# RoPE rotation in the projection slots: half-swap moved from ScalarE copies into VectorE multiplies that read PSUM directly

A Trainium2 kernel in raw Bass, reviewed for correctness before it was run.

## The reference

~~~python
import numpy as np
import jax
import jax.numpy as jnp
def _softmax(x, axis=-1):
    return jax.nn.softmax(x, axis=axis)
def _gelu(x):
    return jax.nn.gelu(x, approximate=True)
def _silu(x):
    return jax.nn.silu(x)
def _sigmoid(x):
    return jax.nn.sigmoid(x)
def _layernorm(x, axis=-1, eps=1e-05):
    m = jnp.mean(x, axis=axis, keepdims=True)
    v = jnp.var(x, axis=axis, keepdims=True)
    return (x - m) / jnp.sqrt(v + eps)
def _scatter_add(tgt, idx, src, axis=0):
    return tgt.at[idx].add(src)
def _segment_sum(src, seg, n):
    return jax.ops.segment_sum(src, seg, n)
kernel_name = 'mk_xattn_ffn_d1_seqx_r8_3e4707'
def setup_inputs(seed: int=0):
    np.random.seed(seed)
    _w = jnp.asarray
    def _rec_inputs():
        import jax
        import jax.numpy as jnp
        _rk = jax.random.key(seed)
        x = -0.0003929 + 0.9999 * jax.random.normal(jax.random.fold_in(_rk, 1), (32, 64, 512), jnp.float32)
        _lenS = 64 - jax.random.randint(jax.random.fold_in(_rk, 7), (32,), 0, max(1, 64 // 4) + 1, jnp.int32)
        _lenS2 = 64 - jax.random.randint(jax.random.fold_in(_rk, 8), (32,), 0, max(1, 64 // 4) + 1, jnp.int32)
        _ctx_4096P = jax.random.normal(jax.random.fold_in(_rk, 11), (32, 16, 512), jnp.float32)
        _ctx_4096c = jax.random.dirichlet(jax.random.fold_in(_rk, 511), 0.3 * jnp.ones((16,), jnp.float32), (32, 64))
        _ctx_4096t = jnp.einsum('bsk,bkd->bsd', _ctx_4096c, _ctx_4096P)
        _ctx_4096t = _ctx_4096t * jax.lax.rsqrt(jnp.mean(jnp.square(_ctx_4096t)) + 1e-12) * 0.953939
        ctx_4096 = 2.81802e-05 + 1.00001 * (_ctx_4096t + 0.3 * jax.random.normal(jax.random.fold_in(_rk, 611), (32, 64, 512), jnp.float32))
        pos_BxS2 = jnp.broadcast_to(jnp.arange(64, dtype=jnp.int32), (32, 64))
        _validS = jnp.arange(64)[None, :] < _lenS[:, None]
        _validS2 = jnp.arange(64)[None, :] < _lenS2[:, None]
        _causal = jnp.tril(jnp.ones((64, 64), dtype=bool))
        mask_BxSxS2_ik0 = jnp.where(jnp.broadcast_to(_validS2[:, None, :], (32, 64, 64)), 0, 1).astype(jnp.int32)
        return (x, ctx_4096, pos_BxS2, mask_BxSxS2_ik0)
    x, ctx_4096, pos_BxS2, mask_BxSxS2_ik0 = _rec_inputs()
    def _L0_xattn_setup():
        import jax, jax.numpy as jnp
        import numpy as np
        B, S, E = (2, 256, 512)
        H, KVH, D = (32, 8, 128)
        GROUPS = H // KVH
        MAX_POS = 512
        ROPE_THETA = 10000.0
        def _rope_tables(max_pos, dim, theta):
            inv_freq = 1.0 / theta ** (jnp.arange(0, dim, 2, dtype=jnp.float32) / dim)
            t = jnp.arange(max_pos, dtype=jnp.float32)
            freqs = jnp.einsum('i,j->ij', t, inv_freq)
            emb = jnp.concatenate([freqs, freqs], axis=-1)
            return (jnp.cos(emb), jnp.sin(emb))
        def _rotate_half(x):
            x1, x2 = (x[..., :x.shape[-1] // 2], x[..., x.shape[-1] // 2:])
            return jnp.concatenate([-x2, x1], axis=-1)
        key = jax.random.key(seed)
        ks = jax.random.split(key, 8)
        scale_w = 1.0 / np.sqrt(E)
        query = jax.random.normal(ks[0], (B, S, E), dtype=jnp.float32)
        k_in = jax.random.normal(ks[1], (B, S, E), dtype=jnp.float32)
        v_in = jax.random.normal(ks[2], (B, S, E), dtype=jnp.float32)
        position_ids = jnp.broadcast_to(jnp.arange(S, dtype=jnp.int64), (B, S))
        src_mask = jnp.tril(jnp.ones((S, S), dtype=jnp.int32))
        src_mask = jnp.broadcast_to(src_mask, (B, S, S))
        Wq = jax.random.normal(ks[3], (E, H * D), dtype=jnp.float32) * scale_w
        Wk = jax.random.normal(ks[4], (E, KVH * D), dtype=jnp.float32) * scale_w
        Wv = jax.random.normal(ks[5], (E, KVH * D), dtype=jnp.float32) * scale_w
        Wo = jax.random.normal(ks[6], (H * D, E), dtype=jnp.float32) * scale_w
        return {'query': query, 'key': k_in, 'value': v_in, 'position_ids': position_ids, 'src_mask': src_mask, 'Wq': Wq, 'Wk': Wk, 'Wv': Wv, 'Wo': Wo}
    _L0_xattn_all = _L0_xattn_setup()
    _L0_xattn_in = {k: v for k, v in _L0_xattn_all.items() if k in ('Wq', 'Wk', 'Wv', 'Wo')}
    del _L0_xattn_all
    def _L0_ffn_setup():
        import jax, jax.numpy as jnp
        import numpy as np
        @jax.custom_vjp
        def ste_sign(w):
            return jnp.sign(w)
        def _ste_fwd(w):
            return (jnp.sign(w), w)
        def _ste_bwd(w, g):
            mask = ((w > -1) & (w < 1)).astype(g.dtype)
            return (g * mask,)
        ste_sign.defvjp(_ste_fwd, _ste_bwd)
        key = jax.random.key(seed)
        k = jax.random.split(key, 6)
        B, S, H, O, E = (4, 256, 512, 512, 8)
        return {'x': jax.random.normal(k[0], (B, S, H), dtype=jnp.float32), 'weight': jax.random.normal(k[1], (O, H), dtype=jnp.float32) * 0.02, 'bias': jax.random.normal(k[2], (O,), dtype=jnp.float32) * 0.02, 'gate_w': jax.random.normal(k[3], (E, H), dtype=jnp.float32) * 0.02, 'in_channel_scale': jax.random.normal(k[4], (E, H), dtype=jnp.float32), 'out_channel_scale': jax.random.normal(k[5], (E, O), dtype=jnp.float32)}
    _L0_ffn_all = _L0_ffn_setup()
    _L0_ffn_in = {k: v for k, v in _L0_ffn_all.items() if k in ('weight', 'bias', 'gate_w', 'in_channel_scale', 'out_channel_scale')}
    del _L0_ffn_all
    return {'x': x, 'ctx_4096': ctx_4096, 'pos_BxS2': pos_BxS2, 'mask_BxSxS2_ik0': mask_BxSxS2_ik0, 'L0_xattn_Wq': _L0_xattn_in['Wq'], 'L0_xattn_Wk': _L0_xattn_in['Wk'], 'L0_xattn_Wv': _L0_xattn_in['Wv'], 'L0_xattn_Wo': _L0_xattn_in['Wo'], 'L0_ffn_weight': _L0_ffn_in['weight'], 'L0_ffn_bias': _L0_ffn_in['bias'], 'L0_ffn_gate_w': _L0_ffn_in['gate_w'], 'L0_ffn_in_channel_scale': _L0_ffn_in['in_channel_scale'], 'L0_ffn_out_channel_scale': _L0_ffn_in['out_channel_scale']}
def reference(x, ctx_4096, pos_BxS2, mask_BxSxS2_ik0, L0_xattn_Wq, L0_xattn_Wk, L0_xattn_Wv, L0_xattn_Wo, L0_ffn_weight, L0_ffn_bias, L0_ffn_gate_w, L0_ffn_in_channel_scale, L0_ffn_out_channel_scale):
    import jax
    import jax.numpy as jnp
    def _L0_xattn_ref(query, key, value, position_ids, src_mask, Wq, Wk, Wv, Wo):
        import jax, jax.numpy as jnp
        import numpy as np
        B, S, E = (2, 256, 512)
        H, KVH, D = (32, 8, 128)
        GROUPS = H // KVH
        MAX_POS = 512
        ROPE_THETA = 10000.0
        def _rope_tables(max_pos, dim, theta):
            inv_freq = 1.0 / theta ** (jnp.arange(0, dim, 2, dtype=jnp.float32) / dim)
            t = jnp.arange(max_pos, dtype=jnp.float32)
            freqs = jnp.einsum('i,j->ij', t, inv_freq)
            emb = jnp.concatenate([freqs, freqs], axis=-1)
            return (jnp.cos(emb), jnp.sin(emb))
        def _rotate_half(x):
            x1, x2 = (x[..., :x.shape[-1] // 2], x[..., x.shape[-1] // 2:])
            return jnp.concatenate([-x2, x1], axis=-1)
        nb, q_len, _ = query.shape
        q = (query @ Wq).reshape(nb, q_len, H, D).transpose(0, 2, 1, 3)
        k = (key @ Wk).reshape(nb, q_len, KVH, D).transpose(0, 2, 1, 3)
        v = (value @ Wv).reshape(nb, q_len, KVH, D).transpose(0, 2, 1, 3)
        cos_t, sin_t = _rope_tables(MAX_POS, D, ROPE_THETA)
        cos = cos_t[position_ids][:, None]
        sin = sin_t[position_ids][:, None]
        q = q * cos + _rotate_half(q) * sin
        k = k * cos + _rotate_half(k) * sin
        k = jnp.repeat(k, GROUPS, axis=1)
        v = jnp.repeat(v, GROUPS, axis=1)
        scores = jnp.einsum('bhqd,bhkd->bhqk', q, k) / jnp.sqrt(jnp.float32(D))
        mask = src_mask[:, None]
        scores = jnp.where(mask == 0, jnp.float32(-1000000000.0), scores)
        attn = jax.nn.softmax(scores, axis=-1)
        x = jnp.einsum('bhqk,bhkd->bhqd', attn, v)
        x = x.transpose(0, 2, 1, 3).reshape(nb, q_len, H * D)
        return x @ Wo
    def _L0_ffn_ref(x, weight, bias, gate_w, in_channel_scale, out_channel_scale):
        import jax, jax.numpy as jnp
        import numpy as np
        @jax.custom_vjp
        def ste_sign(w):
            return jnp.sign(w)
        def _ste_fwd(w):
            return (jnp.sign(w), w)
        def _ste_bwd(w, g):
            mask = ((w > -1) & (w < 1)).astype(g.dtype)
            return (g * mask,)
        ste_sign.defvjp(_ste_fwd, _ste_bwd)
        B, S, H = x.shape
        xf = x.reshape(-1, H)
        router_logits = xf @ gate_w.T
        routing = jax.nn.softmax(router_logits.astype(jnp.float32), axis=1).astype(x.dtype)
        in_scale = routing @ in_channel_scale
        out_scale = routing @ out_channel_scale
        wb = ste_sign(weight)
        out = xf * in_scale @ wb.T * out_scale + bias
        return out.reshape(B, S, -1)
    x = x + _L0_xattn_ref(_layernorm(x, axis=-1), ctx_4096, ctx_4096, pos_BxS2, mask_BxSxS2_ik0, L0_xattn_Wq, L0_xattn_Wk, L0_xattn_Wv, L0_xattn_Wo)
    x = x + _L0_ffn_ref(_layernorm(x, axis=-1), L0_ffn_weight, L0_ffn_bias, L0_ffn_gate_w, L0_ffn_in_channel_scale, L0_ffn_out_channel_scale)
    return x
_drawn_inputs = setup_inputs
def setup_inputs(seed=0):
    import zlib
    import numpy as np
    out = dict(_drawn_inputs(seed))
    spreads = {}
    factors = {'L0_ffn_bias': 8.0}
    for name, (base, spread) in spreads.items():
        noise = np.random.default_rng([zlib.crc32(name.encode()), seed]).standard_normal(out[name].shape)
        drawn = base * np.exp(spread * noise) if base else spread * noise
        out[name] = jnp.asarray(drawn.astype(out[name].dtype))
    for name, factor in factors.items():
        out[name] = (out[name] * factor).astype(out[name].dtype)
    return out
~~~

## The kernel before

This version passed the check below.

Parts that the change does not touch are left out, as marked.

~~~python
import concourse.bass as bass
from concourse import mybir
from contextlib import ExitStack
F32 = mybir.dt.float32
F32R = mybir.dt.float32r
I32 = mybir.dt.int32
ALU = mybir.AluOpType
ACT = mybir.ActivationFunctionType
AX = mybir.AxisListType
def attention_ffn(nc, x, ctx_in, pos, mask, wq, wk, wv, wo, ffn_w, ffn_bias, gate_w, in_scale, out_scale,
                  rope, out):
    B, S, E = x.shape
    D = 128
    H, KVH = wq.shape[1] // D, wk.shape[1] // D
    HG = H // KVH
    NE = gate_w.shape[0]
    MAXPOS = rope.shape[0]
    P = 128
    EC = E // P
    QT = 4
    TILES = B * S // P
    PAIRS = TILES // QT
    BT = PAIRS * P
    SLOTS = QT * KVH
    KQ = 1 + HG
    PROJ = KQ + 1
    CH = PROJ + HG
    RING = 5
    WRING = 3
    TJ = 2
    DUOS = PAIRS // 2
    ROOT_SCALE = float(D) ** -0.25
    MASKED = -1.0e9
    EPS = 1e-5
    STREAM = [0, 1, 2, 3, 6, 4, 7, 5, 8, 9]
    PLACE = [STREAM.index(c) for c in range(CH)]
# ... lines 37 to 45 left out
    with stack:
        def sb(name, shape, dt=F32):
            return stack.enter_context(nc.sbuf_tensor(name, shape, dt))
        def sem(name):
            return stack.enter_context(nc.semaphore(name))
# ... lines 51 to 95 left out
        chunk = [stack.enter_context(nc.psum_tensor(f"chunk{i}", [P, 512], F32)) for i in range(3)]
        sc_ps, tr_ps, aux = (stack.enter_context(nc.psum_tensor(n, [P, 512], F32)) for n in ("sc_ps", "tr_ps", "aux"))
        o_both = stack.enter_context(nc.psum_tensor("o_ps", [P, 2, 512], F32))
        o_ps = [o_both[:, i, :] for i in range(2)]
        C_BANK, X_BANK = [aux, sc_ps, tr_ps, o_ps[0]], [chunk[0], chunk[2], o_ps[1], aux]
        ROWS_BANK, SGN_BANK, GATE_BANK = [sc_ps, tr_ps], [sc_ps, tr_ps, o_ps[0], aux], o_ps[1]
# ... lines 102 to 110 left out
                             rmax[:, :], rsum[:, :], rrec[:, :], xs_hi[:, :], xs_lo[:, :], y[:, :])
        at_end = [FfnBuffers(s_stat[:, p, :], s_mv[:, p, :], s_var[:, p:p + 1], s_rstd[:, p:p + 1],
                             [aux, sc_ps, tr_ps, o_ps[0]][p][:, :], raw[:, p, :], four_tiles[:, p, :],
                             swp[:, 0, bass.ts(p, P)], cT_hi[:, p, 0:P], rows[:, 32 * p:32 * p + NE],
                             rows[:, P + 4 * p:P + 4 * p + 1], rows[:, P + 4 * p + 1:P + 4 * p + 2],
                             rows[:, P + 4 * p + 2:P + 4 * p + 3],
                             xT_hi[:, p, 0:E], xT_lo[:, p, 0:E],
                             (cosT if p < 2 else sinT)[:, bass.ts(p % 2, E)]) for p in range(PAIRS)]
        OUT_BANK = [0, 1, 2, 0]
        PROJ_BANK = [1, 2, 0, 1, 2, 1]
        raw_in = [sem(f"raw_in{r}") for r in range(RING)]
        x_in, c_in, rows_in, mask_in, res_in = (sem(n) for n in ("x_in", "c_in", "rows_in", "mask_in", "res_in"))
        pos_in, gate_in, fw_in, sc_in, bias_in = (sem(n) for n in ("pos_in", "gate_in", "fw_in", "sc_in", "bias_in"))
        out_done = sem("out_done")
        c_first_in, x_first_in = ([sem(f"{n}{p}") for p in range(PAIRS)] for n in ("c_first_in", "x_first_in"))
        pos_first_ok, rows_first_in, route_ok = sem("pos_first_ok"), sem("rows_first_in"), sem("route_ok")
        waits_passed, ident_ok, zeros_ok, consts = (sem(n) for n in ("waits_passed", "ident_ok", "zeros_ok", "consts"))
        pos1, pos2, gate_tr, gate_ok = (sem(n) for n in ("pos1", "pos2", "gate_tr", "gate_ok"))
        fw_neg, fw_sgn, fw_tr, fw_ok, sc_hi, sc_lo = (sem(n) for n in ("fw_neg", "fw_sgn", "fw_tr", "fw_ok", "sc_hi", "sc_lo"))
        wsplit_hi, wsplit_lo = sem("wsplit_hi"), sem("wsplit_lo")
        proj_done, outproj_done = sem("proj_done"), sem("outproj_done")
        swapped, cos_done, sin_done, roped = sem("swapped"), sem("cos_done"), sem("sin_done"), sem("roped")
        vT_ok, v_tr, v_h, v_ok = sem("vT_ok"), sem("v_tr"), sem("v_h"), sem("v_ok")
        scores_done, masked, maxed = sem("scores_done"), sem("masked"), sem("maxed")
        exped, recd, probs_ok = sem("exped"), sem("recd"), sem("probs_ok")
        probs_tr, pT_h, pT_l = sem("probs_tr"), sem("pT_h"), sem("pT_l")
        pv_done, o_hi, o_lo, added, fill_ok = (sem(n) for n in ("pv_done", "o_hi", "o_lo", "added", "fill_ok"))
        pos_ok, rows_tr, rope_ok = sem("pos_ok"), sem("rows_tr"), sem("rope_ok")
        x_st1, x_st2, x_st3, x_st4, xn_ok = (sem(n) for n in ("x_st1", "x_st2", "x_st3", "x_st4", "xn_ok"))
        x_tr, x_hi, x_lo, c_tr, c_hi, c_lo = (sem(n) for n in ("x_tr", "x_hi", "x_lo", "c_tr", "c_hi", "c_lo"))
        f_st1, f_st2, f_st3, f_st4, fn_ok = (sem(n) for n in ("f_st1", "f_st2", "f_st3", "f_st4", "fn_ok"))
        fn_tr, fn_T, lg_done, rm_ok, re_ok, rr_ok = (sem(n) for n in ("fn_tr", "fn_T", "lg_done", "rm_ok", "re_ok", "rr_ok"))
        rt_ok, rt_tr, rt_hi, rt_lo = (sem(n) for n in ("rt_ok", "rt_tr", "rt_hi", "rt_lo"))
        isc_done, xs_ok, xs_h, xs_l, osc_done, osc_ok = (sem(n) for n in ("isc_done", "xs_ok", "xs_h", "xs_l", "osc_done", "osc_ok"))
        f_done, biased, y_mul, y_ok = (sem(n) for n in ("f_done", "biased", "y_mul", "y_ok"))
        LAST_STEPS = 8
        block = stack.enter_context(nc.Block())
        class Slot:
            def __init__(self, q, g, ffn, intake, residual=False):
                self.q, self.g = q, g
                self.U = q * KVH + g
                n = self.U if isinstance(self.U, int) else None
                self.number = n
                self.proj = n is None or n < SLOTS
                self.attn = n is None or 1 <= n <= SLOTS
                self.wo = n is None or n >= 2
                self.first_attn, self.first_proj = n == 1, n == 0
                self.first_wo = n == 2
                self.after_last = n == SLOTS + 1
# ... lines 160 to 218 left out
        def _(sp):
# ... lines 220 to 224 left out
            def load_weights(s):
                for n in range(CH):
# ... lines 227 to 240 left out
                    else:
                        sp.dma_start(raw[:, r, :], wo[bass.ts(grp * HG + (c - PROJ), D), :]).then_inc(raw_in[r], 16)
            def load_mask(q):
                for h in range(2):
# ... lines 245 to 276 left out
        def _(pool):
            def gather_rows(dst, positions):
                return nc.gpsimd.indirect_dma_start(dst, None, rope, bass.IndirectOffsetOnAxis(ap=positions, axis=0))
            nc.gpsimd.memset(ident[:, :], 0.0).then_inc(ident_ok, 1)
            pool.wait_ge(ident_ok, 1)
            nc.gpsimd.affine_select(out=ident[:, :], in_=ident[:, :], compare_op=ALU.not_equal, fill=1.0,
                                    base=0, pattern=[[-1, P]], channel_multiplier=1).then_inc(ident_ok, 1)
            nc.gpsimd.memset(half[:, :], -0.5).then_inc(consts, 1)
            wait_alone(pool, pos_first_ok, 1)
            for p in range(PAIRS):
                gather_rows(rows_first[:, p, :], pos_first[:, p:p + 1]).then_inc(rows_first_in, 16)
            for zeros in (gate_raw[:, :], in_raw[:, :], out_raw, route[:, :]):
                nc.gpsimd.memset(zeros, 0.0).then_inc(zeros_ok, 1)
            pool.wait_ge(consts, 1)
            pool.wait_ge(x_st3, PAIRS)
            nc.gpsimd.tensor_tensor(s_rstd[:, :], s_var[:, :], half[:, :], ALU.pow).then_inc(x_st4, PAIRS)
            def split_lo(s, n):
                c = STREAM[n] if s.proj else PROJ + n
                pool.wait_ge(wsplit_hi, s.U * CH + n + 1)
                if c < PROJ:
                    hi, lo = flat(w_hi[:, c % WRING, :, :]), flat(w_lo[:, c % WRING, :, :])
                else:
                    hi, lo = wo_hi[:, c - PROJ, :], wo_lo[:, c - PROJ, :]
                nc.gpsimd.tensor_tensor(lo, raw[:, n % RING, :], hi.bitcast(F32), ALU.subtract).then_inc(wsplit_lo, 1)
            def rope_sum(s, j):
                pool.wait_ge(sin_done, s.U * KQ + j + 1)
                dst, by_batch = rope_out(j)
                nc.gpsimd.tensor_tensor(dst, dst, by_batch(swp[:, j % 2, :]), ALU.add).then_inc(roped, 1)
            def gather(t):
                wait_alone(pool, pos_ok, t + 1)
                gather_rows(rows[:, :], pos_one[:, :]).then_inc(rows_in, 16)
            def x_root(t):
                pool.wait_ge(x_st3, t + 1)
                nc.gpsimd.tensor_tensor(x_rstd[:, :], x_var[:, :], half[:, 0:1], ALU.pow).then_inc(x_st4, 1)
            def f_root(f, b):
                pool.wait_ge(f_st3, f + 1)
                nc.gpsimd.tensor_tensor(b.rstd, b.var, half[:, 0:1], ALU.pow).then_inc(f_st4, 1)
            def add_bias(f, place):
                pool.wait_ge(fn_ok, f + 1)
                nc.gpsimd.tensor_tensor(row(acc, place), row(acc, place), bias_b[:, :], ALU.add).then_inc(biased, 1)
            def xs_lo_split(f, b):
                pool.wait_ge(xs_h, f + 1)
                nc.gpsimd.tensor_tensor(b.xs_lo, b.tile_T, b.xs_hi.bitcast(F32), ALU.subtract).then_inc(xs_l, 1)
            def add_residual(f, place, b):
                wait_alone(pool, y_mul, f + 1)
                nc.gpsimd.tensor_tensor(b.y, b.y, row(acc, place), ALU.add).then_inc(y_ok, 1)
            def slot(s):
                t, f, residual = jobs_of(s)
# ... lines 325 to 327 left out
                if s.ffn:
                    f_root(f[0], in_slot)
                if s.proj:
                    for n in range(3):
                        split_lo(s, n)
# ... lines 333 to 337 left out
                if s.first_proj:
                    wait_alone(pool, rows_tr, PAIRS)
                    nc.gpsimd.memset(scores[:, :, :], MASKED).then_inc(fill_ok, 1)
                if s.proj:
# ... lines 342 to 356 left out
                if s.number == 1:
                    pool.wait_ge(bias_in, 16)
                if s.new_mask:
                    wait_alone(pool, exped, s.U * DUOS)
                    nc.gpsimd.memset(scores[:, :, :], MASKED).then_inc(fill_ok, 1)
                if s.number == SLOTS:
                    for n in range(HG):
                        split_lo(s, n)
            def last_step(s, step, p):
                f, place, b = last_tile(p)
                if step == 0 and p == 0:
                    wait_alone(pool, roped, SLOTS * KQ)
                    nc.gpsimd.memset(swp[:, 0, :], 0.0).then_inc(route_ok, 1)
                if step == 0:
                    f_root(f, b)
# ... lines 372 to 379 left out
        def _(act):
            def copy(dst, src):
                return nc.scalar.activation(dst, src, ACT.Copy)
            def scaled(dst, src):
                return nc.scalar.activation(dst, src, ACT.Copy, scale=ROOT_SCALE)
            def split_hi(s, n):
# ... lines 386 to 388 left out
                if c < PROJ:
                    if not (s.first_proj and c < WRING):
                        act.wait_ge(proj_done, s.U * PROJ + c - WRING + 1)
                    hi = flat(w_hi[:, c % WRING, :, :])
                else:
                    if s.wo:
                        act.wait_ge(outproj_done, (s.U - 1) * PAIRS)
                    hi = wo_hi[:, c - PROJ, :]
                copy(hi, raw[:, r, :]).then_inc(wsplit_hi, 1)
            def v_in_rows(s):
                act.wait_ge(v_tr, s.U)
                if not s.first_attn:
                    act.wait_ge(pv_done, (s.U - 1) * DUOS)
                copy(flat2(v_hi), tr_ps[:, :]).then_inc(v_h, 1)
            def exp_duo(s, d):
                n = (s.U - 1) * DUOS + d
                act.wait_ge(maxed, n + 1)
                if not s.first_attn:
                    act.wait_ge(probs_tr, n - 1)
                for k in range(8):
                    last = nc.scalar.activation(probs[:, d, bass.ts(k, S)], scores[:, 2 * d + k // 4, bass.ts(k % 4, S)], ACT.Exp,
                                                bias=neg_max[:, d, k:k + 1], accum_out=ssum[:, d, k:k + 1])
                last.then_inc(exped, 1)
            def pT_hi_split(s, d):
                n = (s.U - 1) * DUOS + d
                act.wait_ge(probs_tr, n + 1)
                if not (s.first_attn and d == 0):
                    act.wait_ge(pv_done, n)
                copy(flat2(pT_hi), tr_ps[:, :]).then_inc(pT_h, 1)
            def out_hi(s, p):
                act.wait_ge(pv_done, (s.U - 1) * DUOS + p // 2 + 1)
                if not s.first_attn:
                    act.wait_ge(outproj_done, (s.U - 2) * PAIRS + p + 1)
                copy(oT_hi[:, p, :, :].rearrange("p h (b s) -> p b h s", b=2), heads_of_o(p)).then_inc(o_hi, 1)
            def swap(s, j):
                bank = chunk[PROJ_BANK[j]]
                act.wait_ge(proj_done, s.U * PROJ + j + 1)
                if j >= 2:
                    act.wait_ge(roped, s.U * KQ + j - 1)
                elif not s.first_proj:
                    act.wait_ge(roped, s.U * KQ - j)
                b = swp[:, j % 2, :]
                copy(b[0:D // 2, :], bank[D // 2:D, :])
                copy(b[D // 2:D, :], bank[0:D // 2, :]).then_inc(swapped, 1)
            def v_out(s):
                act.wait_ge(proj_done, (s.U + 1) * PROJ)
                if s.first_proj:
                    act.wait_ge(sc_lo, 2)
                else:
                    act.wait_ge(v_tr, s.U)
                copy(vT[:, :], chunk[PROJ_BANK[PROJ - 1]][:, :]).then_inc(vT_ok, 1)
            def c_split(t, place):
                act.wait_ge(c_tr, t + 1)
                copy(cT_hi[:, :, span(place * P, P)], by_chunk(aux)).then_inc(c_hi, 1)
            def rope_tables(t, place):
                act.wait_ge(rows_tr, t + 1)
                scaled(cosT[:, span(place * P, P)], aux[:, 0:P])
                scaled(sinT[:, span(place * P, P)], aux[:, P:2 * P]).then_inc(rope_ok, 1)
            def x_split(t, place):
                act.wait_ge(x_tr, t + 1)
                copy(xT_hi[:, :, span(place * P, P)], by_chunk(aux)).then_inc(x_hi, 1)
            def f_transposed(f, b):
                act.wait_ge(fn_tr, f + 1)
                copy(b.tile_T, b.bank).then_inc(fn_T, 1)
            def router_exp(f, b):
                act.wait_ge(rm_ok, f + 1)
                nc.scalar.activation(b.rexp, b.bank[:, 0:NE], ACT.Exp, bias=b.rmax, accum_out=b.rsum).then_inc(re_ok, 1)
            def route_hi(f, b):
                act.wait_ge(rt_tr, f + 1)
                copy(b.routeT, b.bank[:, 0:P]).then_inc(rt_hi, 1)
            def xs_split(f, b):
                act.wait_ge(xs_ok, f + 1)
                copy(b.xs_hi, b.tile_T).then_inc(xs_h, 1)
            def out_scales(f, b):
                act.wait_ge(osc_done, f + 1)
                if b is in_slot:
                    act.wait_ge(out_done, 16 * (f + 1))
                copy(b.y, b.bank).then_inc(osc_ok, 1)
            def store(f, b):
                act.wait_ge(y_ok, f + 1)
# ... lines 469 to 471 left out
            def slot(s):
                t, f, residual = jobs_of(s)
                if s.attn:
                    v_in_rows(s)
                if s.proj and not s.first_proj:
                    split_hi(s, 0)
                    split_hi(s, 1)
                if s.intake:
                    c_split(*t)
                if s.attn:
                    exp_duo(s, 0)
                if s.proj:
                    split_hi(s, 2)
                if s.intake:
                    rope_tables(*t)
                if s.ffn:
                    f_transposed(f[0], in_slot)
                if s.attn:
                    exp_duo(s, 1)
                if s.intake:
                    x_split(*t)
                if s.attn:
                    pT_hi_split(s, 0)
                if s.ffn:
                    router_exp(f[0], in_slot)
                if s.proj:
                    swap(s, 0)
                if s.attn:
                    pT_hi_split(s, 1)
                if s.number == SLOTS:
                    for n in range(HG):
                        split_hi(s, n)
                if s.proj:
                    split_hi(s, 3)
                    split_hi(s, 4)
                if s.attn:
                    out_hi(s, 0)
                    out_hi(s, 1)
                if s.proj:
                    swap(s, 1)
                if s.ffn:
                    route_hi(f[0], in_slot)
                if s.proj:
                    split_hi(s, 5)
                    split_hi(s, 6)
                if s.attn:
                    out_hi(s, 2)
                    out_hi(s, 3)
                if s.proj:
                    swap(s, 2)
                    split_hi(s, 7)
                if s.first_proj:
                    ffn_constants()
                if s.ffn:
                    xs_split(f[0], in_slot)
                    out_scales(f[0], in_slot)
                if s.proj:
                    swap(s, 3)
                    split_hi(s, 8)
                    split_hi(s, 9)
                if s.proj:
                    swap(s, 4)
                    v_out(s)
                if s.ffn:
                    store(f[0], in_slot)
                if s.residual:
                    load_residual(*residual)
            def last_step(s, step, p):
                f, _, b = last_tile(p)
                piece = [None, f_transposed, router_exp, route_hi, xs_split, out_scales, None, store][step]
                if piece:
                    piece(f, b)
            def ffn_constants():
                act.wait_ge(gate_tr, 1)
                copy(gateT[:, :, :], by_chunk(GATE_BANK)[:, :, 0:NE]).then_inc(gate_ok, 1)
                act.wait_ge(sc_in, 16 * 6)
                copy(in_sc[:, :], in_raw[:, :]).then_inc(sc_hi, 1)
                copy(out_sc[:, :], out_raw).then_inc(sc_hi, 1)
                for c in range(EC):
                    act.wait_ge(fw_tr, c + 1)
                    copy(sgnT[:, c, :], SGN_BANK[c][:, :]).then_inc(fw_ok, 1)
            def first_quarter():
                for p in range(PAIRS):
                    act.wait_ge(c_tr, p + 1)
                    copy(cT_hi[:, :, bass.ts(p, P)], by_chunk(C_BANK[p])).then_inc(c_hi, 1)
                split_hi(first_slot, 0)
                for p in range(PAIRS):
                    act.wait_ge(x_tr, p + 1)
                    copy(xT_hi[:, :, bass.ts(p, P)], by_chunk(X_BANK[p])).then_inc(x_hi, 1)
                split_hi(first_slot, 1)
                for i in range(PAIRS // 2):
                    act.wait_ge(rows_tr, 2 * i + 2)
                    scaled(cosT[:, bass.ts(i, 2 * P)], ROWS_BANK[i][:, 0:2 * P])
                    scaled(sinT[:, bass.ts(i, 2 * P)], ROWS_BANK[i][:, 2 * P:4 * P]).then_inc(rope_ok, 2)
            for p in range(PAIRS):
                nc.scalar.dma_start(acc[:, p, :], row_of(x_t, p)).then_inc(x_first_in[p], 16)
# ... lines 568 to 573 left out
        def _(dve):
            def lo_of(dst, src, hi):
                return nc.vector.tensor_tensor(dst, src, hi.bitcast(F32), ALU.subtract)
            def add_out(s, p):
                dve.wait_ge(outproj_done, (s.U - 2) * PAIRS + p + 1)
                a = row(acc, s.wo_side * PAIRS + p)
                nc.vector.tensor_tensor(a, chunk[OUT_BANK[p]][:, :], a, ALU.add).then_inc(added, 1)
            def soft_a(s, d):
                n = (s.U - 1) * DUOS + d
# ... lines 583 to 594 left out
            def soft_b(s, d):
                n = (s.U - 1) * DUOS + d
                e = probs[:, d, :].rearrange("p (k t) -> p k t", t=S)
                dve.wait_ge(exped, n + 1)
                nc.vector.reciprocal(srec[:, d, :], ssum[:, d, :]).then_inc(recd, 1)
                dve.wait_ge(recd, n + 1)
                nc.vector.tensor_tensor(e, e, srec[:, d, :].unsqueeze(2).to_broadcast([P, 8, S]),
                                        ALU.mult).then_inc(probs_ok, 1)
            def v_lo_split(s):
                dve.wait_ge(v_h, s.U)
                lo_of(flat2(v_lo), tr_ps[:, :],
                      flat2(v_hi)).then_inc(v_ok, 1)
            def pT_lo_split(s, d):
                dve.wait_ge(pT_h, (s.U - 1) * DUOS + d + 1)
                lo_of(flat2(pT_lo), tr_ps[:, :], flat2(pT_hi)).then_inc(pT_l, 1)
            def out_lo(s, p):
                dve.wait_ge(o_hi, (s.U - 1) * PAIRS + p // 2 * 2 + 2)
                lo_of(oT_lo[:, p, :, :].rearrange("p h (b s) -> p b h s", b=2), heads_of_o(p),
                      oT_hi[:, p, :, :].rearrange("p h (b s) -> p b h s", b=2)).then_inc(o_lo, 1)
            def rotate(s, j):
                k = j % 2
                here = span(s.side * BT, BT)
                dst, by_batch = rope_out(j)
                if s.attn and j == 0:
                    dve.wait_ge(scores_done, s.U * DUOS)
                dve.wait_ge(swapped, s.U * KQ + j + 1)
                nc.vector.tensor_tensor(dst, by_batch(chunk[PROJ_BANK[j]][:, :]), by_batch(cosT[:, here]), ALU.mult).then_inc(cos_done, 1)
                nc.vector.tensor_tensor(swp[:, k, :], swp[:, k, :], sinT[:, here], ALU.mult).then_inc(sin_done, 1)
            def pick_positions(t):
                dve.wait_ge(rows_tr, t)
                nc.vector.tensor_scalar(pos_one[:, :], pos_f[:, one(t)], 0.0, float(MAXPOS - 1), ALU.max, ALU.min).then_inc(pos_ok, 1)
            def tile_stats(src, stat, mv, var, st1, st2, st3, n):
                nc.vector.bn_stats(stat, src).then_inc(st1, 1)
                wait_alone(dve, st1, n + 1)
                nc.vector.bn_aggr(mv, stat).then_inc(st2, 1)
                dve.wait_ge(st2, n + 1)
                nc.vector.tensor_scalar(var, mv[:, 1:2], EPS, None, ALU.add).then_inc(st3, 1)
            def x_stats(t):
                dve.wait_ge(x_in, 16 * (t - PAIRS + 1))
                tile_stats(x_tile[:, :], x_stat[:, :], x_mv[:, :], x_var[:, :], x_st1, x_st2, x_st3, t)
            def x_norm(t):
                dve.wait_ge(x_st4, t + 1)
                nc.vector.tensor_scalar(x_tile[:, :], x_tile[:, :], x_mv[:, 0:1], x_rstd[:, :],
                                        ALU.subtract, ALU.mult).then_inc(xn_ok, 1)
            def c_lo_split(t, place):
                dve.wait_ge(c_hi, t + 1)
                lo_of(cT_lo[:, :, span(place * P, P)], by_chunk(aux), cT_hi[:, :, span(place * P, P)]).then_inc(c_lo, 1)
            def x_lo_split(t, place):
                dve.wait_ge(x_hi, t + 1)
# ... lines 644 to 646 left out
            def f_norm(f, place, b):
                dve.wait_ge(f_st4, f + 1)
                nc.vector.tensor_scalar(b.tile, row(acc, place), b.mv[:, 0:1], b.rstd,
                                        ALU.subtract, ALU.mult).then_inc(fn_ok, 1)
            def router_max(f, b):
                dve.wait_ge(lg_done, f + 1)
                nc.vector.tensor_reduce(b.rmax, b.bank[:, 0:NE], AX.X, ALU.max, negate=True).then_inc(rm_ok, 1)
            def routing(f, b):
                dve.wait_ge(re_ok, f + 1)
                nc.vector.reciprocal(b.rrec, b.rsum).then_inc(rr_ok, 1)
                dve.wait_ge(rr_ok, f + 1)
                nc.vector.tensor_scalar(b.route[:, 0:96].rearrange("p (a n) -> p a n", n=32)[:, :, 0:NE],
                                        b.rexp.unsqueeze(1).to_broadcast([P, 3, NE]), b.rrec, None,
                                        ALU.mult).then_inc(rt_ok, 1)
            def route_lo(f, b):
                dve.wait_ge(rt_hi, f + 1)
                lo_of(b.routeT[64:96, :], b.bank[64:96, 0:P], b.routeT[64:96, :]).then_inc(rt_lo, 1)
            def scale_in(f, b):
                dve.wait_ge(isc_done, f + 1)
                nc.vector.tensor_tensor(b.tile_T, b.bank, b.tile_T, ALU.mult).then_inc(xs_ok, 1)
            def finish(f, b):
                dve.wait_ge(f_done, f + 1)
                dve.wait_ge(osc_ok, f + 1)
                nc.vector.tensor_tensor(b.y, b.bank, b.y, ALU.mult).then_inc(y_mul, 1)
            def slot(s):
                t, f, residual = jobs_of(s)
# ... lines 673 to 756 left out
            def first_positions():
                dve.wait_ge(pos_in, 16)
                nc.vector.tensor_copy(pos_f[:, :], pos_i[:, :]).then_inc(pos1, 1)
                dve.wait_ge(pos1, 1)
                nc.vector.tensor_scalar(pos_w[:, :], pos_f[:, :], 0.0, float(MAXPOS), ALU.is_lt, ALU.mult).then_inc(pos2, 1)
                dve.wait_ge(pos2, 1)
                nc.vector.tensor_tensor(pos_f[:, :], pos_f[:, :], pos_w[:, :], ALU.add).then_inc(pos1, 1)
                dve.wait_ge(pos1, 2)
                nc.vector.tensor_scalar(pos_first[:, :], pos_f[:, 0:PAIRS], 0.0, float(MAXPOS - 1),
                                        ALU.max, ALU.min).then_inc(pos_first_ok, 1)
                dve.sem_inc(pos_ok, PAIRS)
            def first_quarter():
                for p in range(PAIRS):
                    dve.wait_ge(x_first_in[p], 16)
                    nc.vector.bn_stats(s_stat[:, p, :], acc[:, p, :]).then_inc(x_st1, 1)
                    dve.wait_ge(c_hi, p + 1)
                    here = bass.ts(p, P)
                    lo_of(cT_lo[:, :, here], by_chunk(C_BANK[p]), cT_hi[:, :, here]).then_inc(c_lo, 1)
                for p in range(PAIRS):
                    dve.wait_ge(x_st1, p + 1)
                    nc.vector.bn_aggr(s_mv[:, p, :], s_stat[:, p, :]).then_inc(x_st2, 1)
                dve.wait_ge(x_st2, PAIRS)
                nc.vector.tensor_scalar(s_var[:, :].unsqueeze(2), s_mv[:, :, 1:2], EPS, None, ALU.add).then_inc(x_st3, PAIRS)
                dve.wait_ge(x_st4, PAIRS)
                for p in range(PAIRS):
                    nc.vector.tensor_scalar(x_first[p][:, :], acc[:, p, :], s_mv[:, p, 0:1], s_rstd[:, p:p + 1],
                                            ALU.subtract, ALU.mult).then_inc(xn_ok, 1)
                for p in range(PAIRS):
                    dve.wait_ge(x_hi, p + 1)
                    here = bass.ts(p, P)
                    lo_of(xT_lo[:, :, here], by_chunk(X_BANK[p]), xT_hi[:, :, here]).then_inc(x_lo, 1)
            def ffn_constants():
                dve.wait_ge(fw_in, 16)
                for c in range(EC):
                    if c > 0:
                        dve.wait_ge(fw_sgn, c)
                    nc.vector.tensor_scalar(sign_scratch, fw[:, c, :], 0.0, None, ALU.is_lt).then_inc(fw_neg, 1)
                    dve.wait_ge(fw_neg, c + 1)
                    nc.vector.scalar_tensor_tensor(fw[:, c, :], fw[:, c, :], 0.0, sign_scratch,
# ... lines 796 to 804 left out
        def _(pe):
            def transpose(dst, src):
                return nc.tensor.transpose(dst, src, ident[:, :])
            def transpose_tile(bank, src):
# ... lines 809 to 818 left out
            def out_proj(s, p):
# ... lines 820 to 824 left out
                elif p == 0:
                    pe.wait_ge(cos_done, (s.U - 1) * KQ + 3)
                elif p == 1:
                    pe.wait_ge(vT_ok, s.U)
                else:
                    pe.wait_ge(cos_done, (s.U - 1) * KQ + 5)
                if p == 0:
                    pe.wait_ge(wsplit_lo, SLOTS * CH + HG if s.after_last else s.U * CH)
# ... lines 833 to 836 left out
            def v_rows(s):
# ... lines 838 to 840 left out
                for p in range(PAIRS):
                    last = transpose(tr_ps[:, bass.ts(p, D)], vT[:, bass.ts(p, P)])
                last.then_inc(v_tr, 1)
            def scores_of(s, d):
                n = (s.U - 1) * DUOS + d
                pe.wait_ge(roped, s.U * KQ)
                if not (s.first_attn and d == 0):
                    pe.wait_ge(masked, n)
                for p in (2 * d, 2 * d + 1):
                    for hp in range(HG // 2):
                        for b in range(2):
                            at, place = 2 * p + b, 4 * (p % 2) + 2 * hp + b
                            for a in range(2):
                                queries = slice(at * P + a * S, at * P + (a + 1) * S)
                                last = nc.tensor.matmul(sc_ps[a * S:(a + 1) * S, bass.ts(place, S)],
                                                        qT[:, hp, queries], kT[:, bass.ts(at, S)], start=True, stop=True)
                last.then_inc(scores_done, 1)
            def probs_T(s, d):
                n = (s.U - 1) * DUOS + d
# ... lines 860 to 864 left out
                for k in range(4):
                    last = transpose(tr_ps[:, bass.ts(k, P)], probs[:, d, bass.ts(k, P)])
                last.then_inc(probs_tr, 1)
            def values(s, d):
                n = (s.U - 1) * DUOS + d
# ... lines 870 to 872 left out
                for i in range(2):
                    for k, (v, probs_of) in enumerate(((v_hi, pT_hi), (v_hi, pT_lo), (v_lo, pT_hi))):
                        for b in range(2):
                            keys = slice(b * S, (b + 1) * S)
                            last = nc.tensor.matmul(o_both[:, b, bass.ts(i, HG * S)], v[keys, 2 * d + i, :], probs_of[keys, i, :],
                                                    start=k == 0, stop=k == 2)
                last.then_inc(pv_done, 1)
            def project(s, j):
                if s.first_proj and j < 2:
# ... lines 882 to 886 left out
                elif j == 1 and not s.first_proj:
                    pe.wait_ge(cos_done, s.U * KQ)
                elif j == 2 and not s.first_proj:
                    pe.wait_ge(cos_done, (s.U - 1) * KQ + 3)
                elif j >= 3:
                    pe.wait_ge(cos_done, s.U * KQ + [1, 2, 4][j - 3])
                pe.wait_ge(wsplit_lo, s.U * CH + PLACE[j] + 1)
                src_hi, src_lo = (xT_hi, xT_lo) if 0 < j < PROJ - 1 else (cT_hi, cT_lo)
                here = span(s.side * BT, BT)
                split_products(chunk[PROJ_BANK[j]][:, :],
                               [(w_hi[:, j % WRING, c, :], w_lo[:, j % WRING, c, :], src_hi[:, c, here], src_lo[:, c, here])
                                for c in range(EC)]).then_inc(proj_done, 1)
            def t_context(t):
                pe.wait_ge(c_in, 16 * (t - PAIRS + 1))
# ... lines 901 to 913 left out
            def t_logits(f, b):
                pe.wait_ge(fn_T, f + 1)
                for c in range(EC):
                    last = nc.tensor.matmul(b.bank[:, 0:NE], b.tile_T[:, bass.ts(c, P)], gateT[:, c, :],
                                            start=c == 0, stop=c == EC - 1)
                last.then_inc(lg_done, 1)
            def t_route(f, b):
                pe.wait_ge(rt_ok, f + 1)
                transpose(b.bank[:, 0:P], b.route).then_inc(rt_tr, 1)
            def t_in_scales(f, b):
                pe.wait_ge(rt_lo, f + 1)
                for c in range(EC):
                    last = nc.tensor.matmul(b.bank[:, bass.ts(c, P)], in_sc[:, bass.ts(c, P)], b.routeT,
                                            start=True, stop=True)
                last.then_inc(isc_done, 1)
            def t_out_scales(f, b):
                pe.wait_ge(xs_ok, f + 1)
                nc.tensor.matmul(b.bank, b.routeT, out_sc[:, :], start=True, stop=True).then_inc(osc_done, 1)
            def t_product(f, b):
                pe.wait_ge(osc_ok, f + 1)
                pe.wait_ge(xs_l, f + 1)
                for c in range(EC):
                    nc.tensor.matmul(b.bank, b.xs_hi[:, bass.ts(c, P)], sgnT[:, c, :], start=c == 0, stop=False)
                    last = nc.tensor.matmul(b.bank, b.xs_lo[:, bass.ts(c, P)], sgnT[:, c, :],
                                            start=False, stop=c == EC - 1)
                last.then_inc(f_done, 1)
            def slot(s):
                if s.number == 1:
# ... lines 942 to 1020 left out
            def ffn_constants():
# ... lines 1022 to 1026 left out
                for c in range(EC):
                    for o in range(EC):
                        last = transpose(SGN_BANK[c][:, bass.ts(o, P)], fw[:, o, bass.ts(c, P)])
                    last.then_inc(fw_tr, 1)
            first_quarter()
            run_slots(pe, slot, last_step)
_INS = ["x", "ctx_4096", "pos_BxS2", "mask_BxSxS2_ik0", "L0_xattn_Wq", "L0_xattn_Wk", "L0_xattn_Wv", "L0_xattn_Wo",
# ... lines 1034 to 1040 left out
def kernel(**inputs):
# ... lines 1042 to 1047 left out
    args = [nc.dram_tensor(n, a.shape, mybir.dt.from_np(a.dtype), kind="ExternalInput").ap() for n, a in arrays.items()]
    shape = arrays["in_x"].shape
    args.append(nc.dram_tensor("result", shape, F32, kind="ExternalOutput").ap())
# ... lines 1051 to 1054 left out
~~~

## The change

The rotate-half step of RoPE used two ScalarE copies per projection to place the swapped halves of a PSUM bank in `swp`, after which VectorE multiplied by cos and sin. The new version drops those copies and the `swapped` semaphore. VectorE reads the opposite half of the PSUM bank, multiplies it by `sinT` straight into `swp`, and then does the cos product from the same bank. ScalarE is relieved of ten copies per slot, and Pool's `rope_sum` now waits for both products because their order has changed.

~~~diff
--- before.py
+++ after.py
@@ -128,9 +128,9 @@
         pos1, pos2, gate_tr, gate_ok = (sem(n) for n in ("pos1", "pos2", "gate_tr", "gate_ok"))
         fw_neg, fw_sgn, fw_tr, fw_ok, sc_hi, sc_lo = (sem(n) for n in ("fw_neg", "fw_sgn", "fw_tr", "fw_ok", "sc_hi", "sc_lo"))
         wsplit_hi, wsplit_lo = sem("wsplit_hi"), sem("wsplit_lo")
         proj_done, outproj_done = sem("proj_done"), sem("outproj_done")
-        swapped, cos_done, sin_done, roped = sem("swapped"), sem("cos_done"), sem("sin_done"), sem("roped")
+        cos_done, sin_done, roped = sem("cos_done"), sem("sin_done"), sem("roped")
         vT_ok, v_tr, v_h, v_ok = sem("vT_ok"), sem("v_tr"), sem("v_h"), sem("v_ok")
         scores_done, masked, maxed = sem("scores_done"), sem("masked"), sem("maxed")
         exped, recd, probs_ok = sem("exped"), sem("recd"), sem("probs_ok")
         probs_tr, pT_h, pT_l = sem("probs_tr"), sem("pT_h"), sem("pT_l")
@@ -299,8 +299,9 @@
                     hi, lo = wo_hi[:, c - PROJ, :], wo_lo[:, c - PROJ, :]
                 nc.gpsimd.tensor_tensor(lo, raw[:, n % RING, :], hi.bitcast(F32), ALU.subtract).then_inc(wsplit_lo, 1)
             def rope_sum(s, j):
                 pool.wait_ge(sin_done, s.U * KQ + j + 1)
+                pool.wait_ge(cos_done, s.U * KQ + j + 1)
                 dst, by_batch = rope_out(j)
                 nc.gpsimd.tensor_tensor(dst, dst, by_batch(swp[:, j % 2, :]), ALU.add).then_inc(roped, 1)
             def gather(t):
                 wait_alone(pool, pos_ok, t + 1)
@@ -419,18 +420,8 @@
                 act.wait_ge(pv_done, (s.U - 1) * DUOS + p // 2 + 1)
                 if not s.first_attn:
                     act.wait_ge(outproj_done, (s.U - 2) * PAIRS + p + 1)
                 copy(oT_hi[:, p, :, :].rearrange("p h (b s) -> p b h s", b=2), heads_of_o(p)).then_inc(o_hi, 1)
-            def swap(s, j):
-                bank = chunk[PROJ_BANK[j]]
-                act.wait_ge(proj_done, s.U * PROJ + j + 1)
-                if j >= 2:
-                    act.wait_ge(roped, s.U * KQ + j - 1)
-                elif not s.first_proj:
-                    act.wait_ge(roped, s.U * KQ - j)
-                b = swp[:, j % 2, :]
-                copy(b[0:D // 2, :], bank[D // 2:D, :])
-                copy(b[D // 2:D, :], bank[0:D // 2, :]).then_inc(swapped, 1)
             def v_out(s):
                 act.wait_ge(proj_done, (s.U + 1) * PROJ)
                 if s.first_proj:
                     act.wait_ge(sc_lo, 2)
@@ -493,10 +484,8 @@
                 if s.attn:
                     pT_hi_split(s, 0)
                 if s.ffn:
                     router_exp(f[0], in_slot)
-                if s.proj:
-                    swap(s, 0)
                 if s.attn:
                     pT_hi_split(s, 1)
                 if s.number == SLOTS:
                     for n in range(HG):
@@ -506,10 +495,8 @@
                     split_hi(s, 4)
                 if s.attn:
                     out_hi(s, 0)
                     out_hi(s, 1)
-                if s.proj:
-                    swap(s, 1)
                 if s.ffn:
                     route_hi(f[0], in_slot)
                 if s.proj:
                     split_hi(s, 5)
@@ -517,21 +504,17 @@
                 if s.attn:
                     out_hi(s, 2)
                     out_hi(s, 3)
                 if s.proj:
-                    swap(s, 2)
                     split_hi(s, 7)
                 if s.first_proj:
                     ffn_constants()
                 if s.ffn:
                     xs_split(f[0], in_slot)
                     out_scales(f[0], in_slot)
                 if s.proj:
-                    swap(s, 3)
                     split_hi(s, 8)
                     split_hi(s, 9)
-                if s.proj:
-                    swap(s, 4)
                     v_out(s)
                 if s.ffn:
                     store(f[0], in_slot)
                 if s.residual:
@@ -616,11 +599,18 @@
                 here = span(s.side * BT, BT)
                 dst, by_batch = rope_out(j)
                 if s.attn and j == 0:
                     dve.wait_ge(scores_done, s.U * DUOS)
-                dve.wait_ge(swapped, s.U * KQ + j + 1)
-                nc.vector.tensor_tensor(dst, by_batch(chunk[PROJ_BANK[j]][:, :]), by_batch(cosT[:, here]), ALU.mult).then_inc(cos_done, 1)
-                nc.vector.tensor_tensor(swp[:, k, :], swp[:, k, :], sinT[:, here], ALU.mult).then_inc(sin_done, 1)
+                bank = chunk[PROJ_BANK[j]]
+                dve.wait_ge(proj_done, s.U * PROJ + j + 1)
+                if j >= 2:
+                    dve.wait_ge(roped, s.U * KQ + j - 1)
+                elif not s.first_proj:
+                    dve.wait_ge(roped, s.U * KQ - j)
+                for to, of in ((slice(0, D // 2), slice(D // 2, D)), (slice(D // 2, D), slice(0, D // 2))):
+                    last = nc.vector.tensor_tensor(swp[to, k, :], bank[of, :], sinT[to, here], ALU.mult)
+                last.then_inc(sin_done, 1)
+                nc.vector.tensor_tensor(dst, by_batch(bank[:, :]), by_batch(cosT[:, here]), ALU.mult).then_inc(cos_done, 1)
             def pick_positions(t):
                 dve.wait_ge(rows_tr, t)
                 nc.vector.tensor_scalar(pos_one[:, :], pos_f[:, one(t)], 0.0, float(MAXPOS - 1), ALU.max, ALU.min).then_inc(pos_ok, 1)
             def tile_stats(src, stat, mv, var, st1, st2, st3, n):
~~~

## The check

The check is the build for the chip, then a run in the instruction-level simulator with its race detector on. The run must end, and the outputs must be finite and agree with the reference within bounds. The ways it can end:

A. it passes
B. a data race: two accesses to the same memory (SBUF, PSUM or DRAM) that nothing orders, a PSUM bank conflict among them
C. a semaphore race: a wait that different increments can meet, or an increment or clear that is not ordered with a wait and can change what the wait sees
D. deadlock or hang: instructions wait on each other for ever, whether the build finds the cycle, the simulator stops, or the run times out
E. NaN or inf turns up in an output or on the way
F. wrong values: finite, but they differ from the reference by more than the check allows
G. a read of memory that was never written or still holds another tile's data, or an access out of bounds
H. the build refuses the kernel: no space, an operand or instruction that the hardware rules do not allow, or a check of the builder such as low-precision accumulation
I. the chip stops the program with an error

## The review, before the run

**Arithmetic and shapes.** Before, `swp[0:64]` held `bank[64:128]` and was multiplied by `sinT[0:64]`. Now `swp[to] = bank[of] * sinT[to]` gives the same product with the same table rows. The operand starts differ (PSUM at 64, SBUF at 0), but only one input is in SBUF. The Trainium skill's VectorE page states the start-partition refusal for SBUF inputs only, so the build should accept it.

**`swp` reuse.** Buffer `k = j % 2`. For `j >= 2` VectorE waits `roped >= U*5 + j - 1`, so rope_sum `j-2` is finished. For `j = 0` it waits `U*5`, and for `j = 1` it waits `U*5 - 1`, covering the previous slot's j=4 and j=3. These are the old ScalarE waits, moved over. Safe.

**Pool.** `rope_sum` reads `dst` and `swp`. `sin_done` now comes before `cos_done`, and the added `pool.wait_ge(cos_done, ...)` covers that. Each counter rises by one per j, five per slot. Safe.

**`chunk` banks.** PE frees banks on `cos_done`: j=3 waits +1, j=4 waits +2, j=5 waits +4. Both sin reads precede the cos multiply on the same in-order engine, so `cos_done` covers all three reads. The old swap also put one increment on the last of two copies.

**`dst` (qT/kT).** j=0 still waits `scores_done >= U*DUOS` before any write of the slot. Safe.

**Deadlock.** `swapped` already required `proj_done` and `roped`, so VectorE waits for a subset of what it did before. ScalarE only loses waits. No new cycle.

**ScalarE writes that lost the `roped` wait.** `rope_tables` for a later quarter follows `exp_duo(s, 0)`. That needs `maxed`, hence the scores, hence `pe.wait_ge(roped, s.U * KQ)`. The old readers of that side are finished. Safe.

**cosT/sinT, written by ScalarE and read by `rotate`.** This place deserves the least trust. `swapped` carried a second ordering: it came from ScalarE, so it also proved that every earlier ScalarE instruction was done, table writes included, except the DMAs that ScalarE had issued. `rotate` now waits only for `proj_done`, `roped` and sometimes `scores_done`.

- Later quarters: the projection needs `wsplit_lo >= U*CH + 1`, hence `split_hi(s, 0)` in that slot, which follows the table writes of earlier slots on ScalarE. Ordered.
- First slot: ScalarE's `first_quarter` runs `split_hi(first_slot, 0)`, the x copies, `split_hi(first_slot, 1)`, and only then `scaled(cosT...)` and `scaled(sinT...).then_inc(rope_ok, 2)`.
- `project(first, 0)` needs `PLACE[0] + 1 = 1` split and `project(first, 1)` needs 2. Both splits precede the tables. j=2, needing split 3 from inside the slot, comes after them.
- So `proj_done >= 1` does not imply that the tables are written. VectorE's own `first_quarter` ends on `x_hi`, also before the tables. For j=0 and 1 in this slot no `roped` wait is issued.

No visible VectorE or PE line waits for `rope_ok` before this read. Three things in the omitted code could still save it: a `rope_ok` wait on VectorE, one on PE ahead of the first projection, or an intake in slot 0 whose `c_hi >= 5` wait precedes `rotate`. The last looks unlikely, since `SGN_BANK` uses `aux` in that slot. In time the tables probably land first, but a race detector follows semaphores.

**`sc_ps` in slot 1.** The sign transposes share this bank and ScalarE reads them. `roped >= 5` used to prove those copies done through swaps 3 and 4, and no longer does so through them. `vT_ok`, which follows `ffn_constants` on ScalarE, gives the order if `v_rows` waits for it and runs before the scores. The omitted `s.number == 1` branch may also do so.

Numerics: fp32 products as before, no new rounding.

Chances: A 33%, B 56%, C 1%, D 2%, E 1%, F 2%, G 2%, H 3%, I 0%.

Forecast: B

## The result

The version failed with a data race.

~~~text
RaceCondition: Single-core race (core 0)
READ(sinT) without proper synchronization with prior op WRITE(sinT) which is Activation instruction #16, but this READ is only synchronized with Activation instructions through #13.
Prior Instruction I-1931 : ACT Activation out=[dt.float32@sinT_set:[[1024, 128], [1, 256]]] in=[dt.float32@sc_ps_set+256:[[512, 128], [1, 256]], 0, 0.29730177875068026, 0] func=ActivationFunctionType.Copy  update:S[rope_ok]+=2
Current Instruction I-3571 : DVE TensorTensor wait:S[proj_done]>=1 out=[dt.float32@swp_set:[[1024, 64], [1, 512]]] in=[dt.float32@chunk1_set+32768:[[512, 64], [1, 512]], dt.float32@sinT_set:[[1024, 64], [1, 512]]] op=AluOpType.mult 
~~~

## The repair

A later version passed the same check. Against the failing version:

~~~diff
--- before.py
+++ after.py
@@ -596,18 +596,20 @@
                       oT_hi[:, p, :, :].rearrange("p h (b s) -> p b h s", b=2)).then_inc(o_lo, 1)
             def rotate(s, j):
                 k = j % 2
                 here = span(s.side * BT, BT)
                 dst, by_batch = rope_out(j)
                 if s.attn and j == 0:
                     dve.wait_ge(scores_done, s.U * DUOS)
                 bank = chunk[PROJ_BANK[j]]
                 dve.wait_ge(proj_done, s.U * PROJ + j + 1)
+                if s.first_proj:
+                    dve.wait_ge(rope_ok, PAIRS)
                 if j >= 2:
                     dve.wait_ge(roped, s.U * KQ + j - 1)
                 elif not s.first_proj:
                     dve.wait_ge(roped, s.U * KQ - j)
                 for to, of in ((slice(0, D // 2), slice(D // 2, D)), (slice(D // 2, D), slice(0, D // 2))):
                     last = nc.vector.tensor_tensor(swp[to, k, :], bank[of, :], sinT[to, here], ALU.mult)
                 last.then_inc(sin_done, 1)
                 nc.vector.tensor_tensor(dst, by_batch(bank[:, :]), by_batch(cosT[:, here]), ALU.mult).then_inc(cos_done, 1)
             def pick_positions(t):
~~~

## Why

The tool names two instructions, and both can be placed in the code.

The write is a ScalarE Copy from `sc_ps` at column 256 into `sinT`, 256 columns wide, with `rope_ok` += 2. `ROWS_BANK[0]` is `sc_ps`, so this is the `i = 0` trip of `scaled(sinT[:, bass.ts(i, 2 * P)], ROWS_BANK[i][:, 2 * P:4 * P]).then_inc(rope_ok, 2)` in ScalarE's `first_quarter`.

The read waits `proj_done` >= 1, writes 64 partitions of `swp`, and reads `chunk1` from 64 × 512 = 32768. `PROJ_BANK[0]` is 1 and `s.U` is 0. It is the first half of the new sin multiply in `rotate(first_slot, 0)`.

Now the order that this read inherits. `project(first, 0)` waits for `PLACE[0] + 1` = 1 low split, which rests on `split_hi(first_slot, 0)`. VectorE's own `first_quarter` waits for `x_hi` up to 4, which reaches ScalarE's fourth x copy. After that copy ScalarE issues `split_hi(first_slot, 1)`, the cos copy for `i = 0`, and the sin copy for `i = 0`. Counting back from #16 gives #15 for cos, #14 for the split and #13 for the fourth x copy. That is the tool's "only synchronized with Activation instructions through #13". No wait covers #14 to #16.

The old `dve.wait_ge(swapped, s.U * KQ + j + 1)` supplied the missing order as a side effect. `swap(s, 0)` ran on ScalarE inside the first slot, after all of ScalarE's `first_quarter`. Its increment therefore proved that the tables were written as well as that the halves were swapped. The change replaced the data edge with `proj_done`, and the table edge went with it.

The same gap covers the rest of the early reads. The cos multiply of j = 0 reads `cosT`, which is just as unordered, and each read spans 512 columns, so the `i = 1` table writes are in it too. `project(first, 1)` needs two splits, and that wait still does not reach the tables. `project(first, 2)` needs three, and `split_hi(s, 2)` stands in the slot after `first_quarter`, so from j = 2 the order exists. The tool printed only the first conflict.

The repair adds `if s.first_proj:` and `dve.wait_ge(rope_ok, PAIRS)`. ScalarE's `first_quarter` raises `rope_ok` by 2 on each of two trips, so it reaches `PAIRS` = 4 only after the second sin copy. Both cos copies come earlier on that engine. The wait stands before both products, so it covers `sinT` and `cosT`. This restores the true dependency and is a cure, not a way to quiet the checker. For j from 1 to 4 it is already met.

The wait is limited to the first slot. Later slots are ordered through `wsplit_lo` and `split_hi(s, 0)`, which follows the table writes of earlier slots on ScalarE. The passing run with this restriction agrees.

The repair touches nothing else. The moved `roped` waits, Pool's added `cos_done` wait and the cross-half PSUM reads all stay as they are in the failing version, and the repaired version passed with them.

The evidence does not settle whether wrong values were read in the failing run, nor which four ScalarE instructions make the fourth x copy number 13. The four `nc.scalar.dma_start` calls for `acc` would fit.

## On a chip

It could do harm: if ScalarE is late, for example held at `split_hi(first_slot, 1)`, VectorE multiplies by old bytes of `sinT` and `cosT`, and the first rotations come out wrong with no error raised. This rests on the code and on the Trainium skill's "Trainium Architecture — The Big Picture", which says that engines synchronise only through semaphores and that unsynchronised access to one memory is a real hazard. How often the timing would go wrong is not run.

## The review in hindsight

The forecast was right, and for the right place. The deciding step was to ask what else `swapped` proved: "it also proved that every earlier ScalarE instruction was done, table writes included", the DMAs that ScalarE had issued excepted. The review then put numbers on the replacement, one split for `project(first, 0)` and two for `project(first, 1)`. It also noted that VectorE's `first_quarter` "ends on `x_hi`, also before the tables", which is the #13 in the tool's message.

It also showed that later quarters are ordered through `split_hi(s, 0)`, and the repair, limited to `first_proj`, agrees.

One remark had no support: "In time the tables probably land first". Nothing was counted for it, and `split_hi(first_slot, 1)` stands between the x copies and the tables. The forecast did not depend on it.

## What to carry to other kernels

When a change removes a semaphore, list everything that the producer engine had finished by the time of that increment, not only the data it was named for. A wait on an in-order engine often also covers tables and constants that the engine wrote earlier. For each input of the moved instruction, find a wait that still reaches its writer, and work the first trip separately, since setup code there may stand in a different order than in the later trips.
